# A change to a kernel

A Trainium2 kernel in raw Bass. Each change is traced through the code before it is run; then its result is given, and at the end why.

## The inputs

From the reference program:

~~~python
kernel_name = 'mk_flamingo_gated_d2_seqx_r8_7da77b'
~~~

The reference program's inputs, by name, type and shape:

~~~text
x: float32 [32, 64, 256]
ctx_512: float32 [32, 64, 64]
g_xattn: float32 [2]
g_ffn: float32 [2]
L0_ffn_W_up: float32 [1024, 256]
L0_ffn_W_gate: float32 [1024, 256]
L0_ffn_W_down: float32 [256, 1024]
L1_xattn_Wq: float32 [2048, 256]
L1_xattn_w_kc_q: float32 [16, 128, 192]
L1_xattn_w_kc_kv: float32 [16, 128, 64]
L1_xattn_W_qr: float32 [16, 192, 64]
L1_xattn_W_kr: float32 [16, 64, 64]
L1_xattn_Wo: float32 [256, 2048]
L1_ffn_router_weight: float32 [64, 256]
L1_ffn_e_bias: float32 [64]
L1_ffn_w_gate: float32 [64, 256, 88]
L1_ffn_w_up: float32 [64, 256, 88]
L1_ffn_w_down: float32 [64, 88, 256]
L1_ffn_sh_gate: float32 [256, 88]
L1_ffn_sh_up: float32 [256, 88]
L1_ffn_sh_down: float32 [88, 256]
~~~

## The kernel

This version passes the check below. Parts that the changes do not touch are left out, as marked.

~~~python
import numpy as np
import concourse.bass as bass
from concourse import mybir
from contextlib import ExitStack
F32 = mybir.dt.float32
F16 = mybir.dt.float16
F32R = mybir.dt.float32r
U32 = mybir.dt.uint32
ALU = mybir.AluOpType
ACT = mybir.ActivationFunctionType
AX = mybir.AxisListType
P = 128
B, S, D = 32, 64, 256
TOK = B * S
TILES = TOK // P
T = 64
DC = 64
EPS_LN = 1e-5
KVH, G, HD = 8, 4, 8
DE = 1024
ME = DE // P
CH = 512
CHUNKS = TOK // CH
QT = CH // P
XS = 2048.0
H1, HK, DCQ = 16, 128, 192
HP = H1 // 2
QR = 2 * DCQ // P
E, I1, NG, TOPG, TOPK, CAP = 64, 88, 8, 4, 8, 128
# ... lines 30 to 35 left out
C_ID, C_ONES, C_TRI, C_KM, C_CQ, C_SQ, C_CK, C_SK, C_GT, C_TOK, C_EB, C_POS, C_PAD = np.cumsum(
    [0, 128, 128, 128, 8, 192, 192, 64, 64, 64, 16, 64, 128]).tolist()
C_ALL = C_PAD + 1
# ... lines 39 to 67 left out
    ones = np.zeros((2, KVH, 2, KVH, T), np.float32)
# ... lines 69 to 71 left out
def wait(eng, sem, value):
    if not isinstance(value, int) or value > 0:
        eng.wait_ge(sem, value)
# ... lines 75 to 82 left out
def within(t, n=TILES):
    return not isinstance(t, int) or t < n
class Mem:
    def __init__(self, nc, ctx, stage):
        self.nc, self.ctx, self.stage = nc, ctx, stage
    def sb(self, name, shape, dt=F32):
        return self.ctx.enter_context(self.nc.sbuf_tensor(f"{self.stage}_{name}", shape, dt))
    def ps(self, name, shape, dt=F32):
        return self.ctx.enter_context(self.nc.psum_tensor(f"{self.stage}_{name}", shape, dt))
    def sem(self, name):
        return self.nc.alloc_semaphore(f"{self.stage}_{name}")
def program(nc, a, out, xg_dram, acc_dram):
    ctx = ExitStack()
    with ctx:
        g = Mem(nc, ctx, "g")
        cst = g.sb("cst", [P, C_ALL])
        x = g.sb("x", [P, TILES, D])
        gat = g.sb("gat", [P, 4])
# ... lines 101 to 106 stand in the diff
            raw = {name: w.sb(name, shape) for name, shape in (
                ("wqr", [P, H1, 2, 64]), ("wkr", [P, H1, 64]), ("wq", [P, H1, D]), ("wcq", [P, H1, DCQ]),
                ("wo", [P, 2, H1 * HK]), ("wck", [P, H1, DC]))}
            raw_in = {name: w.sem(f"{name}_in") for name in raw}
            with ExitStack() as layer:
                w = Mem(nc, layer, "l0")
                ctxK = w.sb("ctxK", [P, TILES, P], F32R)
                ctxd = w.sb("ctxd", [P, B, DC])
                ones = w.sb("ones", [80, 2 * KVH * T])
                k_up = w.sb("k_up", [P, 2, DE], F16)
                k_gate = w.sb("k_gate", [P, 2, DE], F16)
# ... lines 118 to 138 stand in the diff
    if h == 0:
# ... lines 140 to 146 stand in the diff
            ctx_tok = m.sb("ctx_tok", [P, TILES, DC])
            w3 = [m.sb(n, [P, 2048]) for n in ("w_up", "w_gate", "w_down")]
            pos = m.sb("pos", [P, 2048], F16)
            q3 = [m.sb(n, [P, 2048], F16) for n in ("q_up", "q_gate", "q_down")]
            identh = m.sb("identh", [P, P], F16)
            rot = m.sb("rot", [P, B, DC])
            part = m.sb("part", [P, 3])
            stats = m.sb("stats", [P, TILES, 6])
            graw = m.sb("graw", [P, 4])
        else:
# ... lines 157 to 162 stand in the diff
        done = m.sem("done")
        act_out = m.sem("act_out")
        dve_out = m.sem("dve_out")
# ... lines 166 to 179 stand in the diff
        def copied_out(eng, n):
            wait(eng, act_out, n // 2 + 1)
            wait(eng, dve_out, (n + 1) // 2)
        def copy_out(copy, job, bank, sem):
            kind, n = job
# ... lines 185 to 201 left out
            elif kind == "wo":
                copy(woT[:, 2 * n:2 * n + 2, :], bank[:]).then_inc(sem, 1)
            elif kind == "N":
                copy(NB[:, n, :, :], bank[:, 0:QR * P]).then_inc(sem, 1)
            elif kind == "V":
                copy(VT[0][:, n, :], bank[:, 0:D]).then_inc(sem, 1)
            elif kind in ("up", "gate"):
# ... lines 209 to 216 stand in the diff
                def load(dst, src, name):
                    sp.dma_start(dst, src).then_inc(loaded[name], 16)
                if phase == 0:
                    load(cst[:], a["consts"], "cst")
                    load(ctx_tok[:], a["ctx_512"].rearrange("(n b) t d -> (b t) n d", b=2), "ctx")
                    load(ones[64:80], a["key_ones"], "ones")
                    for h in range(2):
                        load(ctxd[64 * h:64 * h + 64], a["ctx_512"].rearrange("b t d -> t b d"), "ctxd")
            @block.scalar
            def _(act):
                if phase == 0:
                    for k, name in enumerate(("L0_ffn_W_up", "L0_ffn_W_gate", "L0_ffn_W_down")):
                        act.dma_start(w3[k][:], a[name].rearrange("(u p) d -> p u d", p=P)).then_inc(loaded[f"w{k}"], 16)
                    act.dma_start(graw[:, 0:2], a["g_xattn"].rearrange("(o g) -> o g", o=1).to_broadcast([P, 2])).then_inc(loaded["g"], 16)
                    act.dma_start(graw[:, 2:4], a["g_ffn"].rearrange("(o g) -> o g", o=1).to_broadcast([P, 2])).then_inc(loaded["g"], 16)
# ... lines 232 to 239 stand in the diff
            def _(pool):
                if phase == 1:
                    for w in (qrT, krT):
# ... lines 243 to 251 stand in the diff
                pool.tensor_tensor(rot[:, :, half:DC], ctxd[:, :, 0:half], sin[:, :, half:DC].to_broadcast([P, B, half]), ALU.mult)
                pool.tensor_tensor(kvr[:], ctxd[:], cst[:, C_CK:C_CK + DC].unsqueeze(1).to_broadcast([P, B, DC]), ALU.mult).then_inc(pchain, 1)
                pool.wait_ge(pchain, 1)
                pool.tensor_tensor(kvr[:], kvr[:], rot[:], ALU.add).then_inc(pchain, 1)
# ... lines 256 to 258 left out
            def _(dve):
                n_chain = [0]
                def link(ins):
                    n_chain[0] += 1
# ... lines 263 to 271 stand in the diff
                            prod = banks[(n - 1) % 8][:, 0:2 * DCQ].rearrange("p (u q) -> p u q", u=2)
                            for (dst, src), (lead, _) in zip(by_pair(k % 2, Cw[1][:, :, k // 2, :], prod), by_pair(k % 2, high, prod)):
                                last = dve.tensor_tensor(dst, src, lead, ALU.subtract)
                            last.then_inc(dve_out, 1)
                        elif kind == "Vl":
                            dve.wait_ge(act_out, n // 2 + 1)
                            dve.tensor_tensor(VT[1][:, k, :], banks[(n - 1) % 8][:, 0:D], VT[0][:, k, :].bitcast(F32), ALU.subtract).then_inc(dve_out, 1)
                        else:
                            dve.wait_ge(done, n + 1)
                            copy_out(dve.tensor_copy, jobs[n], banks[n % 8], dve_out)
                    return
# ... lines 283 to 313 stand in the diff
                        dve.wait_ge(act_out, n // 2 + 1)
                        four = slice(4 * k, 4 * k + 4)
                        dve.tensor_tensor(ctxK[64:P, four, :], banks[(n - 1) % 8][0:64, :].rearrange("p (n c) -> p n c", n=4),
                                          ctxK[0:64, four, :].bitcast(F32), ALU.subtract).then_inc(dve_out, 1)
# ... lines 318 to 330 stand in the diff
                        continue
                    if n >= 8:
                        copied_out(pe, n - 7)
                    if kind == "ctx":
# ... lines 335 to 343 stand in the diff
                            for u in range(2):
                                c = 192 * h + 96 * u
                                last = pe.transpose(bank[0:64, c:c + 96], wqr[0:96, 2 * k + h, u, :], ident[0:96, 0:96])
                    elif kind == "kr":
                        pe.wait_ge(loaded["wkr"], 16)
# ... lines 349 to 371 left out
                    elif kind in ("up", "gate"):
                        pe.wait_ge(quant, {"up": 1, "gate": 2}[kind])
                        src = q3[{"up": 0, "gate": 1}[kind]][:].rearrange("p (u d) -> p u d", u=ME)
                        for u in range(ME):
                            last = pe.transpose(bank[:].bitcast(F16)[:, P * u:P * u + P], src[:, u, P * k:P * k + P], identh[:])
                    elif kind == "down":
                        pe.wait_ge(quant, 3)
                        for u in range(ME):
# ... lines 380 to 413 stand in the diff
    dve.bn_stats(st[:], xt[:]).then_inc(added, 1)
    dve.wait_ge(added, 4 * n + 2)
    dve.tensor_scalar(x[:, t, :], xt[:], 1.0, None, ALU.mult)
# ... lines 417 to 425 stand in the diff
        xt = m.sb("xt", [P, D])
# ... lines 427 to 437 left out
        q_ps = m.ps("q_ps", [P, G, P])
# ... lines 439 to 464 left out
        with nc.Block() as block:
            @block.sync
            def _(sp):
                for name, dst, src in (
                        ("wqr", raw["wqr"][0:96], a["L1_xattn_W_qr"].rearrange("h (u q) r -> q h u r", u=2)),
                        ("wkr", raw["wkr"][0:64], a["L1_xattn_W_kr"].rearrange("h c r -> c h r")),
                        ("wq", raw["wq"][:], a["L1_xattn_Wq"].rearrange("(h k) d -> k h d", h=H1)),
                        ("wcq", raw["wcq"][:], a["L1_xattn_w_kc_q"].rearrange("h k q -> k h q")),
# ... lines 473 to 478 stand in the diff
                    pool.memset(vB[u][:], 0.0).then_inc(init, 1)
# ... lines 480 to 485 left out
                def keys(t, u):
                    for b in range(2):
                        wait(pool, sT_done, 4 * t - 6 + 2 * b)
                        wait(pool, k_copied, 2 * t - 3 + b)
                        src = ctxK[:, t, T * b:T * b + T].bitcast(F32).unsqueeze(1).to_broadcast([P, KVH, T])
                        mask = cst[:, C_KM:C_KM + 8].unsqueeze(2).to_broadcast([P, KVH, T])
                        pool.tensor_tensor(k1[u][:, b], src, mask, ALU.mult).then_inc(k_ready, 1)
                def values(t, u):
                    wait(pool, pv_done, t - 1)
                    for h in range(2):
                        rows = slice(64 * h, 64 * h + 64)
                        for b in range(2):
                            src = ctxd[rows, 2 * t + b, :].rearrange("p (n h d) -> p n h d", n=4, h=2)[:, :, h, :]
# ... lines 499 to 510 left out
                values(0, 0)
# ... lines 512 to 517 stand in the diff
                        last = dve.tensor_scalar(xn[u][:, :, k, :].rearrange("p g (j d) -> p j g d", j=KVH), x[:, t, :].rearrange("p (j g d) -> p j g d", j=KVH, g=G),
# ... lines 519 to 562 left out
                for t in (TILES - 2, TILES - 1):
                    output(t)
# ... lines 565 to 570 stand in the diff
                    act.copy(q1[u][:].rearrange("p b g s -> p g b s"), q_ps[:].rearrange("p g (b s) -> p g b s", b=2)).then_inc(q_lead, 1)
                def keys(t, u, b):
                    act.wait_ge(k_ready, 2 * t + b + 1)
                    wait(act, sT_done, 4 * t - 6 + 2 * b)
                    act.copy(k2[u][0:64, b], k1[u][0:64, b].bitcast(F32)).then_inc(k_copied, 1)
                def maximum(t, u):
                    act.wait_ge(mT_done, t + 1)
                    wait(act, sT_done, 4 * t - 4)
                    act.copy(q2[u][64:80], mT_ps[:]).then_inc(mT_copied, 1)
# ... lines 580 to 624 left out
                def maximum(t, u):
                    pe.wait_ge(split, 2 * t + 2)
                    wait(pe, mT_copied, 1 * t)
                    for n in range(4):
                        last = pe.transpose(mT_ps[:, n, :], ms[:, n, :].bitcast(F32), ident)
                    last.then_inc(mT_done, 1)
# ... lines 631 to 681 left out
        last = dve.tensor_scalar(xn[:, q, :], x[:, t, :], ln_mv[:, t, 0:1], ln_rs[:, bass.ds(t, 1)], ALU.subtract, ALU.mult)
    last.then_inc(xn_ready, 1)
def over_chunks(eng, step):
# ... lines 685 to 687 left out
    step(CHUNKS - 1)
# ... lines 689 to 694 stand in the diff
        xn = m.sb("xn", [P, QT, D])
# ... lines 696 to 716 left out
        added = m.sem("added")
# ... lines 718 to 723 stand in the diff
                def x_low(c):
                    for k in range(2):
                        dve.wait_ge(xh_done, 2 * c + k + 1)
                        dve.scalar_tensor_tensor(xl[:, k, :], xT_ps[:, k, :], XS, xh[:, k, :], ALU.mult, ALU.subtract).then_inc(xl_done, 1)
# ... lines 728 to 750 left out
                x_low(0)
# ... lines 752 to 757 stand in the diff
                        act.mul(xh[:, k, :], xT_ps[:, k, :], XS).then_inc(xh_done, 1)
                def silus(c, n):
                    act.wait_ge(u_done, 8 * c + n + 1)
                    wait(act, h_done, 8 * c + n - 1)
                    act.activation(sg[n % 2][:], u_ps[n % 2][:], ACT.Silu, scale=fsc[:, 0:1]).then_inc(silu, 1)
# ... lines 763 to 806 left out
def attention1(nc, cst, x, ln_mv, ln_rs, gat, ident, Cw, NB, VT, kvr, raw):
    with ExitStack() as ctx:
# ... lines 809 to 823 left out
        qr = [[blocks8[:, QR * u + r, :] for r in range(QR)] for u in range(2)]
# ... lines 825 to 829 left out
        q_ps = [m.ps(f"q_ps{r}", [P, CH]) for r in range(QR)]
# ... lines 831 to 833 left out
        zeroed = m.sem("zeroed")
# ... lines 835 to 851 left out
        summed = m.sem("summed")
# ... lines 853 to 869 left out
        FINAL = range(TILES - QT, TILES)
        with nc.Block() as block:
# ... lines 872 to 900 left out
            def _(dve):
# ... lines 902 to 922 left out
                def maximum(t):
                    dve.wait_ge(s_done, t + 1)
                    for k in range(2):
                        dve.tensor_reduce(mx[:, 8 * k:8 * k + 8], s_ps[k][:].rearrange("p (h t) -> p h t", t=T), AX.X, ALU.max).then_inc(maxed, 1)
# ... lines 927 to 933 left out
                def normalise(t):
                    dve.wait_ge(exped, t + 1)
                    dve.tensor_reduce(sm[:], sc, AX.X, ALU.add).then_inc(summed, 1)
                    dve.wait_ge(summed, 2 * t + 1)
                    dve.reciprocal(rs[:], sm[:]).then_inc(summed, 1)
                    dve.wait_ge(summed, 2 * t + 2)
                    dve.tensor_tensor(sc, sc, rs[:].unsqueeze(2).to_broadcast([P, H1, T]), ALU.mult).then_inc(pnorm, 1)
# ... lines 941 to 970 left out
                over_rounds(dve, step)
# ... lines 972 to 984 stand in the diff
                def values(t):
# ... lines 986 to 990 left out
                def queries(c, i):
# ... lines 992 to 994 left out
                    if hp < EARLY:
                        wait(act, moved, 1 * c)
                        dst = qe
                    else:
                        dst = qn
                        wait(act, s_done, QT * (c - 1) if i == 0 else QT * c)
                    act.copy(dst[:, hp, :], n_ps[:]).then_inc(n_copied, 1)
                def keys(t, u):
                    act.wait_ge(kB_done, t + 1)
                    wait(act, s_done, t - 1)
                    act.copy(kB[u][:], s_ps[0][:, 0:2 * P]).then_inc(kB_copied, 1)
                def exps(t):
                    act.wait_ge(shifted, t + 1)
                    act.activation(sc, sc, ACT.Exp).then_inc(exped, 1)
                def probs(t, src):
                    for k in range(2):
                        act.wait_ge(p_done, 2 * t + k + 1)
                        if k == 0:
                            wait(act, v_done, t)
                        act.copy(pT[:, 4 * k:4 * k + 4, :], src[k][:]).then_inc(p_copied, 1)
                def step(c):
# ... lines 1016 to 1036 left out
                    act.wait_ge(n_copied, HP * c + EARLY)
                    act.copy(qn[:, 0:EARLY, :], qe).then_inc(moved, 1)
                over_rounds(act, step)
# ... lines 1040 to 1051 stand in the diff
                    pe.wait_ge(xn_ready, c + 1)
                    wait(pe, shifted, QT * (c - 1))
# ... lines 1054 to 1075 left out
                def keys(c, t, q):
                    pe.wait_ge(vB_ready, t + 1)
                    if q == 0 and projects(c):
                        pe.wait_ge(xT_lead, c + 1)
                        pe.wait_ge(xT_rest, c + 1)
                    wait(pe, shifted, t)
                    for b in range(2):
                        last = pe.transpose(s_ps[0][:, P * b:P * b + P], vB[q % 2][:, b, :], ident)
                    last.then_inc(kB_done, 1)
# ... lines 1085 to 1150 left out
                            transpose_probs(t, v_ps)
# ... lines 1152 to 1168 stand in the diff
        wg = [m.sb(f"wg{b}", [P, 2, I1]) for b in range(XB)]
        wu = [m.sb(f"wu{b}", [P, 2, I1]) for b in range(XB)]
        wd = [m.sb(f"wd{b}", [I1, D]) for b in range(XB)]
        weights = [m.sem(f"weights{b}") for b in range(XB)]
        def load_expert(sp, e, b):
# ... lines 1174 to 1192 stand in the diff
        ul = [m.sb(f"ul{u}", [I1, CH]) for u in range(2)]
        hl = [m.sb(f"hl{u}", [I1, CH]) for u in range(2)]
        ol = [m.sb(f"ol{u}", [P, D]) for u in range(2)]
        scores = m.sb("scores", [P, TILES, E])
# ... lines 1197 to 1206 left out
        sel = m.sb("sel", [P, TILES, E])
# ... lines 1208 to 1213 stand in the diff
        idv = m.sb("idv", [CAP, E])
# ... lines 1215 to 1223 left out
        chain = m.sem("chain")
        selected = m.sem("selected")
# ... lines 1226 to 1232 stand in the diff
        xn_ready = m.sem("xn_ready")
# ... lines 1234 to 1245 left out
        hot = m.sem("hot")
        tok_ready = m.sem("tok_ready")
        listed = m.sem("listed")
# ... lines 1249 to 1258 stand in the diff
                sp.dma_start(xg_dram[TOK:ROWS], zero[0:CAP, :]).then_inc(stored, 16)
                rows = xg_dram[0:TOK].rearrange("(n p) w -> p n w", p=P)
                for c in range(CHUNKS):
                    sp.wait_ge(xn_ready, c + 1)
                    sp.dma_start(rows[:, QT * c:QT * c + QT, 0:D], xn[:, QT * c:QT * c + QT, :]).then_inc(stored, 16)
# ... lines 1264 to 1269 left out
            def _(pool):
# ... lines 1271 to 1278 left out
                for c in range(CHUNKS):
                    if c + 1 < CHUNKS:
                        hidden(c + 1)
                    for t in range(QT * c, QT * c + QT):
                        pool.wait_ge(o_copied, t + 1)
# ... lines 1284 to 1289 stand in the diff
                        last = act.copy(xT[:, k, CH * c:CH * c + CH], xT_ps[k][:])
# ... lines 1291 to 1318 left out
            def _(pe):
# ... lines 1320 to 1334 left out
                def gate_up(c):
                    for w, ps, used, done in ((swg, g_ps, g_silu, g_done), (swu, u_ps, u_copied, u_done)):
                        wait(pe, used, c)
# ... lines 1338 to 1344 stand in the diff
                transposes(0)
# ... lines 1346 to 1364 left out
                for t in range(TILES):
                    pe.wait_ge(tok_ready, t + 1)
                    for k in range(TOPK):
                        last = pe.matmul(id_ps[:], at_pos[:, t, k, :], tok_e[t % 2][:, k, :],
                                         start=(t == 0 and k == 0), stop=(t == TILES - 1 and k == TOPK - 1))
# ... lines 1370 to 1375 stand in the diff
                    ins.then_inc(chain, 1)
                    dve.wait_ge(chain, n_chain[0])
# ... lines 1378 to 1384 stand in the diff
                    last = tt(biased[:, part, :], scores[:, part, :], bias[:].unsqueeze(1).to_broadcast([P, QT, E]), ALU.add)
# ... lines 1386 to 1431 left out
                for k in range(2):
                    part = slice(8 * k, 8 * k + 8)
# ... lines 1434 to 1438 left out
                for t in range(TILES):
# ... lines 1440 to 1451 stand in the diff
                link(dve.tensor_copy(idT[:], idv[:]))
# ... lines 1453 to 1466 left out
        summed = [m.sem(f"summed{u}") for u in range(2)]
# ... lines 1468 to 1502 left out
            def _(sp):
                def step(e, r, b):
                    if not isinstance(e, int) or e + XB < E:
                        sp.wait_ge(y_done, e + 1)
                        load_expert(sp, e + XB, b)
                over_experts(sp, step)
            @block.scalar
            def _(act):
                def step(e, r, b):
                    u = b % 2
                    act.wait_ge(xT_done, e + 1)
                    wait(act, gu_done, e - 1)
                    act.copy(xT[u][:], xT_ps[u][:]).then_inc(xT_copied, 1)
                    act.wait_ge(gu_done, e + 1)
                    wait(act, hid, 2 * e - 2)
                    act.activation(sg[u][:], gu_ps[u][:, 0, :], ACT.Sigmoid).then_inc(sig, 1)
                over_experts(act, step)
# ... lines 1520 to 1572 left out
        part = [m.sb(f"part{u}", [P, TILES, D]) for u in range(2)]
        loaded = [m.sem(f"loaded{c}") for c in range(CHUNKS)]
        summed = m.sem("summed")
        stored = m.sem("stored")
# ... lines 1577 to 1583 left out
            def _(sp):
                load(sp, 0)
                for c in range(CHUNKS):
                    n = slice(QT * c, QT * c + QT)
                    sp.wait_ge(summed, 2 * c + 2)
                    sp.dma_start(rows[:, n], part[0][:, n]).then_inc(stored, 16)
                sp.wait_ge(stored, 16 * CHUNKS)
            @block.scalar
            def _(act):
                load(act, 1)
            @block.vector
            def _(dve):
                for c in range(CHUNKS):
                    n = slice(QT * c, QT * c + QT)
                    dve.wait_ge(loaded[c], 32)
                    dve.tensor_tensor(part[0][:, n], part[0][:, n], part[1][:, n], ALU.add).then_inc(summed, 1)
                    dve.wait_ge(summed, 2 * c + 1)
                    dve.tensor_tensor(part[0][:, n], part[0][:, n], x[:, n], ALU.add).then_inc(summed, 1)
# ... lines 1602 to 1604 left out
def kernel(**inputs):
# ... lines 1606 to 1611 left out
    a = {name[3:]: nc.dram_tensor(name, v.shape, mybir.dt.from_np(v.dtype), kind="ExternalInput").ap() for name, v in arrays.items()}
    out = nc.dram_tensor("out_0", (B, S, D), F32, kind="ExternalOutput").ap()
    xg_dram = nc.dram_tensor("xg_dram", (ROWS, XW), F32, kind="Internal").ap()
    acc_dram = [nc.dram_tensor(f"acc{u}_dram", (ROWS, D), F32, kind="Internal").ap() for u in range(2)]
    program(nc, a, out, xg_dram, acc_dram)
    r = run(nc, [arrays], core_ids=[0])
    return r.results[0]["out_0"]
~~~

## The check

Each version is built for the chip and then run in the instruction-level simulator with its race detector on. The run must end, and the outputs must be finite and agree with the reference within bounds. A version can fail by a data race, a semaphore race, a deadlock, NaN or inf, wrong values, a read of memory that it has not written, or a refusal by the build. The simulator fills memory that was never written with NaN and refuses most reads of bytes that still belong to an earlier tile.

## Change 1, to the kernel above

~~~diff
--- before.py
+++ after.py
@@ -101,6 +101,9 @@
         ln_mv = g.sb("ln_mv", [P, TILES, 2])
         ln_rs = g.sb("ln_rs", [P, TILES])
         ident = cst[:, C_ID:C_ID + P]
+        sh = {name: g.sb(name, shape) for name, shape in (
+            ("rw", [E, D]), ("bias", [P, E]), ("swg", [P, 2, I1]), ("swu", [P, 2, I1]), ("swd", [I1, D]))}
+        sh_in = g.sem("sh_in")
         with ExitStack() as both:
             w = Mem(nc, both, "b")
             kvr = w.sb("kvr", [P, B, DC])
@@ -118,21 +121,17 @@
                 k_down = w.sb("k_down", [P, ME, D], F16)
                 tern = w.sb("tern", [P, 3, 3])
                 fsc = w.sb("fsc", [P, 4])
-                prep(nc, a, 0, raw, raw_in, cst, x, gat, ident, ctxK, ctxd, ones, k_up, k_gate, k_down, tern, fsc, None, None, None, kvr, ln_mv)
-                inverse_std(nc, "i0", ln_mv, ln_rs)
-                attention0(nc, a, cst, x, ln_mv, ln_rs, gat, ident, ctxK, ctxd, ones, raw, raw_in)
-                inverse_std(nc, "i1", ln_mv, ln_rs)
+                prep(nc, a, 0, raw, raw_in, cst, x, gat, ident, ctxK, ctxd, ones, k_up, k_gate, k_down, tern, fsc, None, None, None, kvr, ln_mv, ln_rs)
+                attention0(nc, a, cst, x, ln_mv, ln_rs, gat, ident, ctxK, ctxd, ones, raw, raw_in, sh, sh_in)
                 ffn0(nc, x, ln_mv, ln_rs, ident, k_up, k_gate, k_down, fsc)
             with ExitStack() as layer:
                 w = Mem(nc, layer, "l1")
                 Cw = [w.sb(f"Cw{n}", [P, 2, HP, 2 * DCQ], F32R) for n in range(2)]
                 NB = w.sb("NB", [P, HP, QR, P])
                 VT = [w.sb(f"VT{n}", [P, HP, D], F32R) for n in range(2)]
-                prep(nc, a, 1, raw, raw_in, cst, x, gat, ident, None, None, None, None, None, None, None, None, Cw, NB, VT, kvr, ln_mv)
-                inverse_std(nc, "i2", ln_mv, ln_rs)
+                prep(nc, a, 1, raw, raw_in, cst, x, gat, ident, None, None, None, None, None, None, None, None, Cw, NB, VT, kvr, ln_mv, ln_rs)
                 attention1(nc, cst, x, ln_mv, ln_rs, gat, ident, Cw, NB, VT, kvr, raw)
-        inverse_std(nc, "i3", ln_mv, ln_rs)
-        moe(nc, a, cst, x, ln_mv, ln_rs, gat, ident, out, xg_dram, acc_dram)
+        moe(nc, a, cst, x, ln_mv, ln_rs, gat, ident, out, xg_dram, acc_dram, sh, sh_in)
 def by_pair(h, dst, src):
     src = src.rearrange("p u (s q) -> p u s q", s=2)
     first = dst[:, :, 0:2 * P].rearrange("p u (s q) -> p u s q", s=2)
@@ -140,7 +139,7 @@
         return [(first[:, :, :, 0:96], src)]
     return [(first[:, :, :, 96:P], src[:, :, :, 0:32]),
             (dst[:, :, 2 * P:3 * P].rearrange("p u (s q) -> p u s q", s=2), src[:, :, :, 32:96])]
-def prep(nc, a, phase, raw, raw_in, cst, x, gat, ident, ctxK, ctxd, ones, k_up, k_gate, k_down, tern, fsc, Cw, NB, VT, kvr, ln_mv):
+def prep(nc, a, phase, raw, raw_in, cst, x, gat, ident, ctxK, ctxd, ones, k_up, k_gate, k_down, tern, fsc, Cw, NB, VT, kvr, ln_mv, ln_rs):
     with ExitStack() as ctx:
         m = Mem(nc, ctx, f"p{phase}")
         if phase == 0:
@@ -157,6 +156,7 @@
             wq, wcq, wck, wqr, wkr, wo = (raw[name] for name in ("wq", "wcq", "wck", "wqr", "wkr", "wo"))
             qrT = m.sb("qrT", [P, HP, 2 * DCQ])
             krT = m.sb("krT", [P, HP, P])
+            std = InverseStd(m)
             woT = wq
         banks = [m.ps(f"bank{n}", [P, 512]) for n in range(8)]
         loaded = raw_in if phase == 1 else {n: m.sem(f"ld_{n}") for n in ("cst", "ones", "ctx", "ctxd", "w0", "w1", "w2", "g", "x")}
@@ -166,14 +166,15 @@
         zeroed = m.sem("zeroed")
         if phase == 0:
             absum = m.sem("absum")
+            summed = m.sem("summed")
             quant = m.sem("quant")
             chain = m.sem("dve_chain")
             pchain = m.sem("pool_chain")
             gats = m.sem("gats")
         if phase == 0:
-            jobs = [(kind, n) for n in range(4) for kind in ("ctx", "ctxl")] + [("sum", 0), ("up", 0), ("up", 1), ("gate", 0), ("gate", 1), ("down", 0), ("down", 1)]
+            jobs = [(kind, n) for n in range(4) for kind in ("ctx", "ctxl")] + [("up", 0), ("up", 1), ("gate", 0), ("gate", 1), ("down", 0), ("down", 1)]
         else:
-            jobs = [("qr", n) for n in range(HP)] + [(kind, n) for n in range(H1) for kind in ("C", "Cl")] + [("kr", 0)]
+            jobs = [(kind, n) for n in range(H1) for kind in ("C", "Cl")] + [("qr", n) for n in range(HP)] + [("kr", 0)]
             jobs += [("wo", n) for n in range(HP)] + [("N", n) for n in range(HP - 1)]
             jobs += [(kind, n) for n in range(HP) for kind in ("V", "Vl")] + [("N", HP - 1)]
         at = {j: n for n, j in enumerate(jobs)}
@@ -209,8 +210,6 @@
                 copy((k_up if kind == "up" else k_gate)[:, n, :], bank[:].bitcast(F16)).then_inc(sem, 1)
             elif kind == "down":
                 copy(k_down[:, :, P * n:P * n + P], bank[:].bitcast(F16).rearrange("p (m i) -> p m i", m=ME)).then_inc(sem, 1)
-            elif kind == "sum":
-                copy(tern[:, :, 0], bank[:, 0:3]).then_inc(sem, 1)
         with nc.Block() as block:
             @block.sync
             def _(sp):
@@ -232,8 +231,11 @@
                     act.dma_start(x[:], a["x"].rearrange("b s d -> (b s) d").rearrange("(n p) d -> p n d", p=P)).then_inc(loaded["x"], 16)
                     act.wait_ge(loaded["g"], 32)
                     act.activation(gat[:], graw[:], ACT.Tanh).then_inc(gats, 1)
-                act.wait_ge(zeroed, 1 if phase == 0 else 2)
+                if phase == 1:
+                    std.scalar(act)
                 for n in range(0, len(jobs), 2):
+                    if jobs[n] == ("qr", 0):
+                        act.wait_ge(zeroed, 2)
                     act.wait_ge(done, n + 1)
                     copy_out(act.copy, jobs[n], banks[n % 8], act_out)
             @block.gpsimd
@@ -243,9 +245,9 @@
                         pool.memset(w[:], 0.0).then_inc(zeroed, 1)
                     return
                 pool.wait_ge(loaded["cst"], 16)
+                pool.tensor_copy(identh[:], ident).then_inc(zeroed, 1)
                 pool.wait_ge(loaded["ctxd"], 32)
                 pool.wait_ge(loaded["ones"], 16)
-                pool.tensor_copy(identh[:], ident).then_inc(zeroed, 1)
                 half = DC // 2
                 sin = cst[:, C_SK:C_SK + DC].unsqueeze(1)
                 pool.tensor_tensor(rot[:, :, 0:half], ctxd[:, :, half:DC], sin[:, :, 0:half].to_broadcast([P, B, half]), ALU.mult)
@@ -263,9 +265,11 @@
                     ins.then_inc(chain, 1)
                     dve.wait_ge(chain, n_chain[0])
                 if phase == 1:
-                    dve.wait_ge(zeroed, 2)
+                    std.vector(dve, ln_mv, ln_rs)
                     for n in range(1, len(jobs), 2):
                         kind, k = jobs[n]
+                        if jobs[n] == ("qr", 1):
+                            dve.wait_ge(zeroed, 2)
                         if kind == "Cl":
                             dve.wait_ge(act_out, n // 2 + 1)
                             high = Cw[0][:, :, k // 2, :].bitcast(F32)
@@ -283,31 +287,21 @@
                 for k in range(3):
                     dve.wait_ge(loaded[f"w{k}"], 16)
                     dve.tensor_reduce(part[:, k:k + 1], w3[k][:], AX.X, ALU.add, apply_absolute_value=True).then_inc(absum, 1)
-                def quantise():
-                    dve.wait_ge(act_out, at["sum", 0] // 2 + 1)
-                    link(dve.tensor_scalar(tern[:, :, 0], tern[:, :, 0], 1.0 / (DE * D), 1e-8, ALU.mult, ALU.add))
-                    dve.tensor_scalar(tern[:, :, 1], tern[:, :, 0], 0.5, None, ALU.mult)
-                    link(dve.tensor_scalar(tern[:, :, 2], tern[:, :, 0], -0.5, None, ALU.mult))
-                    for k in range(3):
-                        wait(dve, quant, k)
-                        link(dve.tensor_scalar(pos[:], w3[k][:], tern[:, k, 2:3], None, ALU.is_lt))
-                        dve.scalar_tensor_tensor(q3[k][:], w3[k][:], tern[:, k, 1:2], pos[:], ALU.is_gt, ALU.subtract).then_inc(quant, 1)
-                    dve.wait_ge(gats, 1)
-                    dve.tensor_scalar(fsc[:, 0:1], tern[:, 0, 0:1], 1.0 / XS, None, ALU.mult)
-                    link(dve.tensor_scalar(fsc[:, 3:4], tern[:, 0, 0:1], 4.0 * XS, None, ALU.mult))
-                    link(dve.reciprocal(fsc[:, 1:2], fsc[:, 3:4]))
-                    link(dve.tensor_tensor(fsc[:, 2:3], tern[:, 0, 0:1], tern[:, 1, 0:1], ALU.mult))
-                    link(dve.tensor_tensor(fsc[:, 3:4], tern[:, 2, 0:1], gat[:, 2:3], ALU.mult))
-                    link(dve.tensor_tensor(fsc[:, 2:3], fsc[:, 2:3], fsc[:, 3:4], ALU.mult))
-                    link(dve.tensor_scalar(fsc[:, 2:3], fsc[:, 2:3], 4.0, None, ALU.mult))
-                dve.wait_ge(loaded["x"], 16)
-                for t in range(TILES):
-                    dve.bn_stats(stats[:, t, :], x[:, t, :]).then_inc(chain, 1)
-                n_chain[0] += TILES
-                dve.wait_ge(chain, n_chain[0])
-                for t in range(TILES):
-                    dve.bn_aggr(ln_mv[:, t, :], stats[:, t, :])
-                dve.wait_ge(zeroed, 1 if phase == 0 else 2)
+                    dve.wait_ge(summed, k + 1)
+                    link(dve.tensor_scalar(tern[:, k, 0:1], banks[2 * k + 1][:, 0:1], 1.0 / (DE * D), 1e-8, ALU.mult, ALU.add))
+                    dve.tensor_scalar(tern[:, k, 1:2], tern[:, k, 0:1], 0.5, None, ALU.mult)
+                    link(dve.tensor_scalar(tern[:, k, 2:3], tern[:, k, 0:1], -0.5, None, ALU.mult))
+                    wait(dve, quant, k)
+                    link(dve.tensor_scalar(pos[:], w3[k][:], tern[:, k, 2:3], None, ALU.is_lt))
+                    dve.scalar_tensor_tensor(q3[k][:], w3[k][:], tern[:, k, 1:2], pos[:], ALU.is_gt, ALU.subtract).then_inc(quant, 1)
+                dve.wait_ge(gats, 1)
+                dve.tensor_scalar(fsc[:, 0:1], tern[:, 0, 0:1], 1.0 / XS, None, ALU.mult)
+                link(dve.tensor_scalar(fsc[:, 3:4], tern[:, 0, 0:1], 4.0 * XS, None, ALU.mult))
+                link(dve.reciprocal(fsc[:, 1:2], fsc[:, 3:4]))
+                link(dve.tensor_tensor(fsc[:, 2:3], tern[:, 0, 0:1], tern[:, 1, 0:1], ALU.mult))
+                link(dve.tensor_tensor(fsc[:, 3:4], tern[:, 2, 0:1], gat[:, 2:3], ALU.mult))
+                link(dve.tensor_tensor(fsc[:, 2:3], fsc[:, 2:3], fsc[:, 3:4], ALU.mult))
+                link(dve.tensor_scalar(fsc[:, 2:3], fsc[:, 2:3], 4.0, None, ALU.mult))
                 for n in range(1, len(jobs), 2):
                     kind, k = jobs[n]
                     if kind == "ctxl":
@@ -318,13 +312,22 @@
                     else:
                         dve.wait_ge(done, n + 1)
                         copy_out(dve.tensor_copy, jobs[n], banks[n % 8], dve_out)
-                    if n == at["sum", 0] - 1:
-                        quantise()
+                dve.wait_ge(loaded["x"], 16)
+                for t in range(TILES):
+                    dve.bn_stats(stats[:, t, :], x[:, t, :]).then_inc(chain, 1)
+                n_chain[0] += TILES
+                dve.wait_ge(chain, n_chain[0])
+                for t in range(TILES):
+                    dve.bn_aggr(ln_mv[:, t, :], stats[:, t, :])
             @block.tensor
             def _(pe):
                 if phase == 0:
                     pe.wait_ge(loaded["cst"], 16)
-                pe.wait_ge(zeroed, 1 if phase == 0 else 2)
+                    for k in range(3):
+                        pe.wait_ge(absum, k + 1)
+                        pe.matmul(banks[2 * k + 1][:, 0:1], cst[:, C_ONES:C_ONES + P], part[:, k:k + 1], start=True, stop=True).then_inc(summed, 1)
+                if phase == 0:
+                    pe.wait_ge(zeroed, 1)
                 for n, (kind, k) in enumerate(jobs):
                     bank = banks[n % 8]
                     if kind in ("Cl", "ctxl", "Vl"):
@@ -335,9 +338,6 @@
                         pe.wait_ge(loaded["ctx"], 16)
                         for q in range(4):
                             last = pe.transpose(bank[0:64, P * q:P * q + P], ctx_tok[:, 4 * k + q, :], ident)
-                    elif kind == "sum":
-                        pe.wait_ge(absum, 3)
-                        last = pe.matmul(bank[:, 0:3], cst[:, C_ONES:C_ONES + P], part[:], start=True, stop=True)
                     elif kind == "qr":
                         pe.wait_ge(loaded["wqr"], 16)
                         for h in range(2):
@@ -380,34 +380,31 @@
                             last = pe.transpose(bank[:].bitcast(F16)[:, P * u:P * u + P],
                                                 q3[2][:, DE * k + P * u:DE * k + P * u + P], identh[:])
                     last.then_inc(done, 2 if kind in ("C", "ctx", "V") else 1)
-def inverse_std(nc, stage, ln_mv, ln_rs):
-    with ExitStack() as ctx:
-        m = Mem(nc, ctx, stage)
-        ve = m.sb("ve", [P, TILES])
-        root = m.sb("root", [P, TILES])
-        tmp = m.sb("tmp", [P, TILES])
-        ve_ready = m.sem("ve_ready")
-        rooted = m.sem("rooted")
-        newton = m.sem("newton")
-        with nc.Block() as block:
-            @block.scalar
-            def _(act):
-                act.wait_ge(ve_ready, 1)
-                act.activation(root[:], ve[:], ACT.Sqrt).then_inc(rooted, 1)
-            @block.vector
-            def _(dve):
-                dve.tensor_scalar(ve[:], ln_mv[:, :, 1], EPS_LN, None, ALU.add).then_inc(ve_ready, 1)
-                dve.wait_ge(rooted, 1)
-                dve.reciprocal(ln_rs[:], root[:]).then_inc(newton, 1)
-                dve.wait_ge(newton, 1)
-                dve.tensor_tensor(tmp[:], ln_rs[:], ln_rs[:], ALU.mult).then_inc(newton, 1)
-                dve.wait_ge(newton, 2)
-                dve.tensor_tensor(tmp[:], tmp[:], ve[:], ALU.mult).then_inc(newton, 1)
-                dve.wait_ge(newton, 3)
-                dve.tensor_scalar(tmp[:], tmp[:], -0.5, 1.5, ALU.mult, ALU.add).then_inc(newton, 1)
-                dve.wait_ge(newton, 4)
-                dve.tensor_tensor(ln_rs[:], ln_rs[:], tmp[:], ALU.mult).then_inc(newton, 1)
-                dve.wait_ge(newton, 5)
+class InverseStd:
+    def __init__(self, m):
+        self.ve = m.sb("ve", [P, TILES])
+        self.root = m.sb("root", [P, TILES])
+        self.tmp = m.sb("tmp", [P, TILES])
+        self.ve_ready = m.sem("ve_ready")
+        self.rooted = m.sem("rooted")
+        self.newton = m.sem("newton")
+    def scalar(self, act):
+        act.wait_ge(self.ve_ready, 1)
+        act.activation(self.root[:], self.ve[:], ACT.Sqrt).then_inc(self.rooted, 1)
+    def vector(self, dve, ln_mv, ln_rs):
+        ve, tmp, newton = self.ve, self.tmp, self.newton
+        dve.tensor_scalar(ve[:], ln_mv[:, :, 1], EPS_LN, None, ALU.add).then_inc(self.ve_ready, 1)
+        dve.wait_ge(self.rooted, 1)
+        dve.reciprocal(ln_rs[:], self.root[:]).then_inc(newton, 1)
+        dve.wait_ge(newton, 1)
+        dve.tensor_tensor(tmp[:], ln_rs[:], ln_rs[:], ALU.mult).then_inc(newton, 1)
+        dve.wait_ge(newton, 2)
+        dve.tensor_tensor(tmp[:], tmp[:], ve[:], ALU.mult).then_inc(newton, 1)
+        dve.wait_ge(newton, 3)
+        dve.tensor_scalar(tmp[:], tmp[:], -0.5, 1.5, ALU.mult, ALU.add).then_inc(newton, 1)
+        dve.wait_ge(newton, 4)
+        dve.tensor_tensor(ln_rs[:], ln_rs[:], tmp[:], ALU.mult).then_inc(newton, 1)
+        dve.wait_ge(newton, 5)
 def add_and_count(dve, t, n, y, scale, x, xt, st, mv, ln_mv, added):
     dve.scalar_tensor_tensor(xt[:], y, scale, x[:, t, :], ALU.mult, ALU.add).then_inc(added, 1)
     dve.wait_ge(added, 4 * n + 1)
@@ -417,9 +414,10 @@
     dve.bn_aggr(mv[:], st[:]).then_inc(added, 1)
     dve.wait_ge(added, 4 * n + 3)
     dve.tensor_scalar(ln_mv[:, t, :], mv[:], 1.0, None, ALU.mult).then_inc(added, 1)
-def attention0(nc, a, cst, x, ln_mv, ln_rs, gat, ident, ctxK, ctxd, ones, raw, raw_in):
+def attention0(nc, a, cst, x, ln_mv, ln_rs, gat, ident, ctxK, ctxd, ones, raw, raw_in, sh, sh_in):
     with ExitStack() as ctx:
         m = Mem(nc, ctx, "a")
+        std = InverseStd(m)
         xn = [m.sb(f"xn{u}", [P, G, 2, 64]) for u in range(2)]
         st = m.sb("st", [P, 6])
         mv = m.sb("mv", [P, 2])
@@ -473,6 +471,10 @@
                         ("wo", raw["wo"][:], a["L1_xattn_Wo"].rearrange("(u i) k -> i u k", u=2)),
                         ("wck", raw["wck"][:], a["L1_xattn_w_kc_kv"].rearrange("h k c -> k h c"))):
                     sp.dma_start(dst, src).then_inc(raw_in[name], 16)
+                for dst, src in (("rw", a["L1_ffn_router_weight"]), ("bias", a["L1_ffn_e_bias"].rearrange("(o e) -> o e", o=1).to_broadcast([P, E])),
+                                 ("swg", a["L1_ffn_sh_gate"].rearrange("(k d) i -> d k i", k=2)),
+                                 ("swu", a["L1_ffn_sh_up"].rearrange("(k d) i -> d k i", k=2)), ("swd", a["L1_ffn_sh_down"])):
+                    sp.dma_start(sh[dst][:], src).then_inc(sh_in, 16)
             @block.gpsimd
             def _(pool):
                 for u in range(2):
@@ -512,6 +514,7 @@
                 over_tiles(pool, step, 4)
             @block.vector
             def _(dve):
+                std.vector(dve, ln_mv, ln_rs)
                 def norm(t, u):
                     wait(dve, q_done, t - 1)
                     for k in range(2):
@@ -565,6 +568,7 @@
                     add(t)
             @block.scalar
             def _(act):
+                std.scalar(act)
                 def lead(t, u):
                     act.wait_ge(q_done, t + 1)
                     wait(act, sT_done, 4 * t - 4)
@@ -689,6 +693,7 @@
 def ffn0(nc, x, ln_mv, ln_rs, ident, k_up, k_gate, k_down, fsc):
     with ExitStack() as ctx:
         m = Mem(nc, ctx, "f")
+        std = InverseStd(m)
         st = m.sb("st", [P, 6])
         mv = m.sb("mv", [P, 2])
         xt = m.sb("xt", [P, D])
@@ -718,6 +723,7 @@
         with nc.Block() as block:
             @block.vector
             def _(dve):
+                std.vector(dve, ln_mv, ln_rs)
                 def norm(c):
                     wait(dve, xT_done, 1 * c)
                     normalise_chunk(dve, c, x, ln_mv, ln_rs, xn, xn_ready)
@@ -752,6 +758,7 @@
                 over_chunks(dve, step)
             @block.scalar
             def _(act):
+                std.scalar(act)
                 def x_high(c):
                     act.wait_ge(xT_done, c + 1)
                     for k in range(2):
@@ -972,13 +979,16 @@
                 rest(FINAL[0] - 1)
                 maximum(FINAL[0])
                 shift(FINAL[0])
+                normalise(FINAL[0])
+                maximum(FINAL[1])
                 for t in FINAL:
-                    normalise(t)
                     if within(t + 1):
-                        maximum(t + 1)
                         shift(t + 1)
+                        normalise(t + 1)
                     rest(t)
                     output(t - 1, n_ps)
+                    if within(t + 2):
+                        maximum(t + 2)
                 output(TILES - 1, n_ps)
             @block.scalar
             def _(act):
@@ -1040,12 +1050,15 @@
                 values(FINAL[0] - 1)
                 queries(CHUNKS, 0)
                 keys(FINAL[0], FINAL[0] % 2)
+                exps(FINAL[0])
+                keys(FINAL[1], FINAL[1] % 2)
                 for t in FINAL:
-                    exps(t)
+                    probs(t, q_ps)
                     if within(t + 1):
-                        keys(t + 1, (t + 1) % 2)
-                    probs(t, q_ps)
+                        exps(t + 1)
                     values(t)
+                    if within(t + 2):
+                        keys(t + 2, t % 2)
             @block.tensor
             def _(pe):
                 def transpose_chunk(c):
@@ -1152,17 +1165,18 @@
                 over_rounds(pe, step)
                 values(FINAL[0] - 1, 1)
                 combine(CHUNKS, 0)
-                keys(CHUNKS, FINAL[0], 0)
-                scores(CHUNKS, FINAL[0], 0)
+                for q in range(2):
+                    keys(CHUNKS, FINAL[q], q)
+                    scores(CHUNKS, FINAL[q], q)
                 for q, t in enumerate(FINAL):
-                    if within(t + 1):
-                        keys(CHUNKS, t + 1, q + 1)
-                        scores(CHUNKS, t + 1, q + 1)
+                    transpose_probs(t, q_ps)
                     output(t - 1, n_ps)
-                    transpose_probs(t, q_ps)
                     values(t, t % 2)
+                    if within(t + 2):
+                        keys(CHUNKS, t + 2, q + 2)
+                        scores(CHUNKS, t + 2, q + 2)
                 output(TILES - 1, n_ps)
-def moe(nc, a, cst, x, ln_mv, ln_rs, gat, ident, out, xg_dram, acc_dram):
+def moe(nc, a, cst, x, ln_mv, ln_rs, gat, ident, out, xg_dram, acc_dram, sh, sh_in):
     with ExitStack() as ctx:
         m = Mem(nc, ctx, "m")
         idT = m.sb("idT", [CAP, E], U32)
@@ -1174,19 +1188,16 @@
             sp.dma_start(wg[b][:], a["L1_ffn_w_gate"][bass.ds(e, 1)].rearrange("o (k d) i -> d (o k) i", k=2)).then_inc(weights[b], 16)
             sp.dma_start(wu[b][:], a["L1_ffn_w_up"][bass.ds(e, 1)].rearrange("o (k d) i -> d (o k) i", k=2)).then_inc(weights[b], 16)
             sp.dma_start(wd[b][:], a["L1_ffn_w_down"][bass.ds(e, 1)].rearrange("o i d -> (o i) d")).then_inc(weights[b], 16)
-        route_and_share(nc, a, cst, x, ln_mv, ln_rs, gat, ident, xg_dram, acc_dram, idT, load_expert)
+        route_and_share(nc, a, cst, x, ln_mv, ln_rs, gat, ident, xg_dram, acc_dram, idT, load_expert, sh, sh_in)
         experts(nc, ident, xg_dram, acc_dram, idT, wg, wu, wd, weights, load_expert)
         total(nc, x, out, acc_dram)
-def route_and_share(nc, a, cst, x, ln_mv, ln_rs, gat, ident, xg_dram, acc_dram, idT, load_expert):
+def route_and_share(nc, a, cst, x, ln_mv, ln_rs, gat, ident, xg_dram, acc_dram, idT, load_expert, sh, sh_in):
     with ExitStack() as ctx:
         m = Mem(nc, ctx, "t")
-        rw = m.sb("rw", [E, D])
+        std = InverseStd(m)
+        rw, bias, swg, swu, swd = (sh[name] for name in ("rw", "bias", "swg", "swu", "swd"))
         rwT = m.sb("rwT", [P, 2, E])
-        bias = m.sb("bias", [P, E])
         zero = m.sb("zero", [P, XW])
-        swg = m.sb("swg", [P, 2, I1])
-        swu = m.sb("swu", [P, 2, I1])
-        swd = m.sb("swd", [I1, D])
         xn = m.sb("xn", [P, TILES, D])
         xT = m.sb("xT", [P, 2, TOK])
         gl = [m.sb(f"gl{u}", [I1, CH]) for u in range(2)]
@@ -1208,6 +1219,9 @@
         prev = m.sb("prev", [P, TILES, E])
         top = m.sb("top", [P, TILES, TOPK])
         top_e = m.sb("top_e", [P, TILES, TOPK])
+        toph = m.sb("toph", [P, 2, TILES, TOPK], F16)
+        posh = m.sb("posh", [P, CAP], F16)
+        eh = m.sb("eh", [P, E], F16)
         at_pos = m.sb("at_pos", [P, TILES, TOPK, CAP], F16)
         at_e = m.sb("at_e", [P, TILES, TOPK, E], F16)
         tok_e = [m.sb(f"tok_e{u}", [P, TOPK, E], F16) for u in range(2)]
@@ -1226,7 +1240,6 @@
         gated = m.sem("gated")
         counted = m.sem("counted")
         stored = m.sem("stored")
-        loaded = m.sem("loaded")
         zeroed = m.sem("zeroed")
         rw_done = m.sem("rw_done")
         rw_copied = m.sem("rw_copied")
@@ -1249,10 +1262,6 @@
         with nc.Block() as block:
             @block.sync
             def _(sp):
-                for dst, src in ((rw, a["L1_ffn_router_weight"]), (bias, a["L1_ffn_e_bias"].rearrange("(o e) -> o e", o=1).to_broadcast([P, E])),
-                                 (swg, a["L1_ffn_sh_gate"].rearrange("(k d) i -> d k i", k=2)),
-                                 (swu, a["L1_ffn_sh_up"].rearrange("(k d) i -> d k i", k=2)), (swd, a["L1_ffn_sh_down"])):
-                    sp.dma_start(dst[:], src).then_inc(loaded, 16)
                 sp.wait_ge(zeroed, 1)
                 for acc in acc_dram:
                     sp.dma_start(acc.rearrange("(n p) d -> p n d", p=P), zero[:, 0:D].unsqueeze(1).to_broadcast([P, ROWS // P, D])).then_inc(stored, 16)
@@ -1284,6 +1293,7 @@
                         pool.tensor_tensor(x[:, t, :], x[:, t, :], ol[t % 2][:], ALU.add).then_inc(x_added, 1)
             @block.scalar
             def _(act):
+                std.scalar(act)
                 def activations(c):
                     act.wait_ge(xT_done, c + 1)
                     for k in range(2):
@@ -1338,7 +1348,7 @@
                         for k in range(2):
                             last = pe.matmul(ps[:], w[:, k, :], xT[:, k, CH * c:CH * c + CH], start=(k == 0), stop=(k == 1))
                         last.then_inc(done, 1)
-                pe.wait_ge(loaded, 80)
+                pe.wait_ge(sh_in, 80)
                 for k in range(2):
                     last = pe.transpose(r_ps[:, k, :], rw[:, P * k:P * k + P], ident[0:E, 0:E])
                 last.then_inc(rw_done, 1)
@@ -1370,6 +1380,7 @@
                     last.then_inc(listed, 1)
             @block.vector
             def _(dve):
+                std.vector(dve, ln_mv, ln_rs)
                 n_chain = [0]
                 def link(ins):
                     n_chain[0] += 1
@@ -1378,7 +1389,9 @@
                 tt = dve.tensor_tensor
                 for c in range(CHUNKS):
                     normalise_chunk(dve, c, x, ln_mv, ln_rs, xn[:, QT * c:QT * c + QT, :], xn_ready)
-                dve.wait_ge(loaded, 80)
+                dve.tensor_copy(posh[:], cst[:, C_POS:C_POS + CAP])
+                dve.tensor_copy(eh[:], cst[:, C_EB:C_EB + E])
+                dve.wait_ge(sh_in, 80)
                 for c in range(CHUNKS):
                     dve.wait_ge(sig, c + 1)
                     part = slice(QT * c, QT * c + QT)
@@ -1440,12 +1453,13 @@
                     dve.max(top[:, t, :], w1[:, t, :])
                     last = dve.max(top_e[:, t, :], sel[:, t, :])
                 link(last)
-                link(tt(top[:], top[:], top_e[:], ALU.subtract))
+                link(tt(toph[:, 0], top[:], top_e[:], ALU.subtract))
+                link(dve.tensor_copy(toph[:, 1], top_e[:]))
                 for t in range(TILES):
-                    tt(at_pos[:, t], cst[:, C_POS:C_POS + CAP].unsqueeze(1).to_broadcast([P, TOPK, CAP]),
-                       top[:, t, :].unsqueeze(2).to_broadcast([P, TOPK, CAP]), ALU.is_equal)
-                    tt(at_e[:, t], cst[:, C_EB:C_EB + E].unsqueeze(1).to_broadcast([P, TOPK, E]),
-                       top_e[:, t, :].unsqueeze(2).to_broadcast([P, TOPK, E]), ALU.is_equal).then_inc(hot, 1)
+                    tt(at_pos[:, t], posh[:].unsqueeze(1).to_broadcast([P, TOPK, CAP]),
+                       toph[:, 0, t, :].unsqueeze(2).to_broadcast([P, TOPK, CAP]), ALU.is_equal)
+                    tt(at_e[:, t], eh[:].unsqueeze(1).to_broadcast([P, TOPK, E]),
+                       toph[:, 1, t, :].unsqueeze(2).to_broadcast([P, TOPK, E]), ALU.is_equal).then_inc(hot, 1)
                 dve.wait_ge(listed, TILES)
                 link(dve.tensor_scalar(ide[:], id_ps[:], 0.0, cst[:, C_PAD:C_PAD + 1], ALU.is_equal, ALU.mult))
                 link(dve.scalar_tensor_tensor(idv[:], id_ps[:], -1.0, ide[:], ALU.add, ALU.add))
~~~

### Trace

1. Hunks in order.
- `program`: global `sh` tiles (rw, bias, swg, swu, swd) and `sh_in`; the `inverse_std` calls go; signatures change.
- `prep`: `std` in phase 1, new semaphore `summed`, job `sum` removed, C/Cl jobs ahead of `qr`, `zeroed` waits moved, identh copy earlier, quantising ahead of the ctx jobs through banks 1, 3, 5, statistics last.
- `InverseStd` replaces the function; attention0, ffn0 and route use it.
- attention0 sync: five loads on `sh_in`.
- attention1: the FINAL tail is reordered on DVE, ACT and PE.
- route: local shared weights and `loaded` removed; `toph`, `posh`, `eh` in F16 feed the one-hots.

2. Signatures. The phase 1 call gives eight `None`s after `ident` (ctxK to fsc), then `Cw, NB, VT, kvr, ln_mv, ln_rs`, which matches. Prefixes `p1_`, `a_`, `f_`, `t_` keep the four sets of names apart from each other. Semaphores: 12 of the kind before and 12 after; `summed` is added and `loaded` becomes `sh_in`, so net one more. Whether a hidden tile already bears a name such as `t_tmp` is in omitted lines.

3. Space. `sh` costs 1024+256+704+704+1024 = 3712 bytes in every stage. Prep 1 is roughly raw 60 KiB, kvr 8, globals 21, Cw/NB/VT 76, qrT/krT 16: 181 KiB, plus 3.6, below the roughly 208 KiB of the Trainium skill's SBUF page. Prep 0 comes to about 174 KiB plus 3.6. attention0 and attention1 have omitted allocations, so their totals cannot be formed.

4. Phase 0 sums. PE waits `absum, k + 1`, which follows the `part` column write, and multiplies into `banks[2*k+1][:, 0:1]`, incrementing `summed`. DVE waits `summed, k + 1` and reads that bank. Does another job use banks 1, 3, 5 meanwhile? Jobs 1, 3, 5 are ctxl, which PE skips with `continue`, and DVE reads `banks[(n-1)%8]`, the even ones. The next writer of bank 1 is up1 at n=9, after `copied_out(pe, 2)`: act_out 2, dve_out 1. The first dve_out comes after all three reads in DVE's strict FIFO. Bank 3 (n=11) and bank 5 (n=13) come later still. No collision.

5. Phase 0 counts. Four ctx jobs give `done` 8; up0 at n=8 gives 9, and ACT waits 9; up1 gives 10, and DVE waits 10; down1 at n=13 gives 14. `quant` reaches 1, 2, 3 before up, gate, down as PE asks. `pos` is reused only after `wait(dve, quant, k)`. DVE blocks early on `gats`, but ACT issues that Tanh before any job copy, needing only the g DMA. PE needs no ctx copy before the sums. There is no cycle. Up and down copies swap engine by parity; before, n=9 (DVE) and n=10 (ACT) were already two jobs of kind up, so both engines are legal for it.

6. Removed `zeroed` waits in phase 0: only `identh` depends on that increment, and only PE reads it, after `pe.wait_ge(zeroed, 1)`. Pool's earlier copy needs cst only, waited just above. Closed.

7. Statistics last: `bn_stats` increments `chain` sixteen times, DVE waits, then `bn_aggr` writes `ln_mv` with no increment, and the block ends. Could `std.vector` in attention0 read stale values? The skill's DVE page warns that queue order alone does not make this safe. What block exit emits is not printed. The kernel before the change does rely on it: the last write of `ln_mv` in `add_and_count` has no printed wait in the block's tail, and DVE reads it first thing in the next block, in `inverse_std`. It carries an increment nobody waits for before that read, and that kernel passes, so completion at block exit must be given by the block. The same covers `bn_aggr`; a small doubt remains.

8. Phase 1 order. C/Cl take n=0..31, `qr` 32..39, `kr` 40, as before from 40. `("qr", 0)` is n=32, even, so ACT reaches its wait; `("qr", 1)` is n=33, odd, so DVE reaches its own. Thus every qrT/krT copy follows the memsets (krT at n=40 on ACT). PE at n=32 reuses bank 0: `copied_out(25)` asks act_out 13 and dve_out 13, covering C at 24 and Cl at 25. `done` is 32 after the C jobs and 33 after qr0, matching n+1. Does C read qrT? The C line is omitted; its shapes fit wq against wcq. N comes after kr, as before. `woT = wq` is written only from n=41, after PE has done all C.

9. InverseStd. DVE writes ve and increments `ve_ready`; ACT takes the root; DVE links through `newton` 1..5. Each instance has fresh semaphores. The readers printed (`norm`, `normalise_chunk`) run on DVE after `newton` 5. In attention0, later writes to `ln_mv[:, t]` come from DVE after ve was formed. ACT's wait is met by DVE's first instruction, so nothing hangs. attention1's ln_rs is made in prep 1, before its block.

10. `sh_in`: five DMAs at 16 make 80; PE and DVE both wait 80 before rw, bias, swg, swu or swd are used. The tiles are global, so nothing overlays them while the DMAs land, and `raw_in` is carried across blocks alike.

11. Tail of attention1, t=12..15. PE: K12 S12 K13 S13 T12 O11 V12 K14 S14 T13 O12 V13, so only T and O swap. ACT: K12 E12 K13 P12 E13 V12 K14 P13. DVE: M12 S12 N12 M13 S13 N13 R12 O11 M14 S14 N14 R13.
PE K13 needs `shifted` 13, given by shift(12). ACT K13 needs `kB_done` 14, then S13 can run and M13 gets `s_done` 14. T12 follows N12; P12 needs T12 and `v_done` 12, from values(11).
Does N13 ahead of R12 close a cycle? N13 needs E13, which follows P12, which needs T12, now ahead of O11. None waits on R12. R12's sources, V12 on PE and ACT, are free of N13. K14 needs `shifted` 14, done. Last trip: M15 is issued at t=13, S15/N15 at t=14, and t=15 runs P15, V15, R15, O14, then O15.

12. Buffers there: kB index for t+2 is `t % 2`; PE's `q + 2` has the same parity since 12 is even. pT(13) waits `v_done` 13. q_ps and `sc` waits in transpose_probs and shift are omitted, but each of those resources sees the same sequence over t as before. `mx` for t+2 follows shift(t+1) on DVE.

13. F16 one-hots. Producers: toph linked twice, posh and eh written long before and followed by linked operations. Are values exact? Positions compare against 128 values; integers are exact to 2048. `C_EB` and the formation of `sel` are omitted: a base step of 1024 or more would pass 65504 at the top, while small multiples stay exact. This is the one open value question.

14. Weighing. No printed wait is unmet, no count disagrees, and the reordered tail has no cycle. The riskiest new access is DVE reading banks 1, 3, 5 amid the ctx jobs, closed by `dve.wait_ge(summed, k + 1)` and PE's `continue` on ctxl. Residual risks are the F16 range of `C_EB` (wrong values) and hidden space in the attention stages. Forecast: it passes.

Verdict before the run: it passes the check (chance of passing: 81 in 100).

### Result

The version passed the check.

## Why change 1 passed

A near version failed with a semaphore race:

~~~text
SemaphoreRace: The program ends on core 0 but no engine of the core is ordered after these semaphore increments. Wait for each on core 0 before the program ends (a plain Pool drain also waits for Pool's own DMAs):
  semaphore $100 g_sh_in: SP (I-318) (incremented it to 80)
~~~

From that version to this one (the hunks that bear on the fault; 4 others are left out):

~~~diff
--- before.py
+++ after.py
@@ -92,5 +92,5 @@
     def sem(self, name):
         return self.nc.alloc_semaphore(f"{self.stage}_{name}")
-def program(nc, a, out, xg_dram, acc_dram, upto=9):
+def program(nc, a, out, xg_dram, acc_dram):
     ctx = ExitStack()
     with ctx:
@@ -131,16 +130,7 @@
                 NB = w.sb("NB", [P, HP, QR, P])
                 VT = [w.sb(f"VT{n}", [P, HP, D], F32R) for n in range(2)]
-                if upto >= 3:
-                    prep(nc, a, 1, raw, raw_in, cst, x, gat, ident, None, None, None, None, None, None, None, None, Cw, NB, VT, kvr, ln_mv, ln_rs)
-                    attention1(nc, cst, x, ln_mv, ln_rs, gat, ident, Cw, NB, VT, kvr, raw)
-        if upto >= 4:
-            moe(nc, a, cst, x, ln_mv, ln_rs, gat, ident, out, xg_dram, acc_dram, sh, sh_in)
-        else:
-            s = g.sem("stored")
-            with nc.Block() as block:
-                @block.sync
-                def _(sp):
-                    sp.dma_start(out.rearrange("b s d -> (b s) d").rearrange("(n p) d -> p n d", p=P), x[:]).then_inc(s, 16)
-                    sp.wait_ge(s, 16)
+                prep(nc, a, 1, raw, raw_in, cst, x, gat, ident, None, None, None, None, None, None, None, None, Cw, NB, VT, kvr, ln_mv, ln_rs)
+                attention1(nc, cst, x, ln_mv, ln_rs, gat, ident, Cw, NB, VT, kvr, raw)
+        moe(nc, a, cst, x, ln_mv, ln_rs, gat, ident, out, xg_dram, acc_dram, sh, sh_in)
 def by_pair(h, dst, src):
     src = src.rearrange("p u (s q) -> p u s q", s=2)
@@ -1631,5 +1628,5 @@
     xg_dram = nc.dram_tensor("xg_dram", (ROWS, XW), F32, kind="Internal").ap()
     acc_dram = [nc.dram_tensor(f"acc{u}_dram", (ROWS, D), F32, kind="Internal").ap() for u in range(2)]
-    program(nc, a, out, xg_dram, acc_dram, 3)
+    program(nc, a, out, xg_dram, acc_dram)
     r = run(nc, [arrays], core_ids=[0])
     return r.results[0]["out_0"]
~~~

The place judged here is `sh_in`. The change moves five shared-weight loads into attention0, `sp.dma_start(sh[dst][:], src).then_inc(sh_in, 16)`, and no printed line waits for them until route_and_share. There `pe.wait_ge(sh_in, 80)` and `dve.wait_ge(sh_in, 80)` stand ahead of the router-weight transposes and the later bias read. Five increments of 16 make 80, and the tiles come from `g`, outside the stage scopes.

The near version shows what those waits prevent. It has the same loads but calls `program(..., 3)`, so `if upto >= 4` skips `moe`, and both waits vanish. Its stand-in block waits only for its own store, `sp.wait_ge(s, 16)`. The message names `g_sh_in`, "SP (I-318) (incremented it to 80)", with no engine ordered after it. The rule is the message's own: a DMA's increment that no engine of the core is ordered after must be waited for before the program ends. The Trainium skill's DMA page adds that only the full count shows that the data landed.

In the kernel before the change, `pe.wait_ge(loaded, 80)` and `dve.wait_ge(loaded, 80)` did this job in the loads' own block. Four other hunks between the near version and this one are not printed; the message names only `g_sh_in`.

On a chip. No chip run of this version is shown, and a pass in the simulator leaves that open.

The trace in hindsight. The forecast was right. Step 10 decided the `sh_in` question: 5 × 16 = 80, waited for on PE and DVE. It did not ask what follows if route_and_share is never built, which is the near version's fault.

Step 13's "a base step of 1024 or more would pass 65504 at the top" depends on where the 64 codes start: starting at 0 with step 1024 they would end at 63 × 1024 = 64512, below 65504, and starting at 1024 they would end at 64 × 1024 = 65536, above it. The `C_EB` values are not printed.

The result settles, for the simulator, the doubts about `bn_aggr` at block end (step 7), space in the attention stages (step 3) and F16 values (step 13). Step 8 on what C reads, step 12 on `q_ps` and `sc`, and step 13 on `C_EB` rested on left-out lines.

To carry over. When loads are moved to an earlier stage, check that their semaphore's full count is still waited for before the first read, and that the stage holding that wait is really built, since here skipping it left increments that nothing was ordered after.
